# A change to a kernel

A Trainium2 kernel in raw Bass. Each change is traced through the code before it is run; then its result is given, and at the end why.

## The inputs

From the reference program:

~~~python
kernel_name = 'mk_seq_preln_d1_jaxref_r8_724a04'
_drawn_inputs = setup_inputs
def setup_inputs(seed: int=0):
    np.random.seed(seed)
    _w = jnp.asarray
    def _L0_attn_setup():
        import jax, jax.numpy as jnp
        import numpy as np
        B, S, D, H = (4, 1024, 128, 16)
        HD = D // H
        def elu_feature_map(x):
            return jax.nn.elu(x) + 1.0
        key = jax.random.key(seed)
        k1, k2, k3 = jax.random.split(key, 3)
        x = jax.random.normal(k1, (B, S, D), dtype=jnp.float32)
        w_qkv = jax.random.normal(k2, (3 * D, D), dtype=jnp.float32) * D ** (-0.5)
        w_out = jax.random.normal(k3, (D, D), dtype=jnp.float32) * D ** (-0.5)
        return {'x': x, 'w_qkv': w_qkv, 'w_out': w_out}
    _L0_attn_in = _L0_attn_setup()
    def _L0_ffn_setup():
        import jax, jax.numpy as jnp
        import numpy as np
        import math
        B, S, H, I, E = (4, 256, 128, 512, 8)
        TOP_K = 2
        CAPACITY_FACTOR = 1.25
        key = jax.random.key(seed)
        k1, k2, k3, k4, k5 = jax.random.split(key, 5)
        x = jax.random.normal(k1, (B, S, H), dtype=jnp.float32)
        W_router = jax.random.normal(k2, (E, H), dtype=jnp.float32) * (1.0 / math.sqrt(H))
        b_router = jnp.zeros((E,), dtype=jnp.float32)
        experts_inter = jax.random.normal(k3, (E, H, I), dtype=jnp.float32) * 0.02
        experts_out = jax.random.normal(k4, (E, I, H), dtype=jnp.float32) * 0.02
        return {'x': x, 'W_router': W_router, 'b_router': b_router, 'experts_inter': experts_inter, 'experts_out': experts_out}
    _L0_ffn_in = _L0_ffn_setup()
    _d = {'L0_attn_x': _L0_attn_in['x'], 'L0_attn_w_qkv': _L0_attn_in['w_qkv'], 'L0_attn_w_out': _L0_attn_in['w_out'], 'L0_ffn_W_router': _L0_ffn_in['W_router'], 'L0_ffn_b_router': _L0_ffn_in['b_router'], 'L0_ffn_experts_inter': _L0_ffn_in['experts_inter'], 'L0_ffn_experts_out': _L0_ffn_in['experts_out']}
    _x0 = _d['L0_attn_x']
    _d['L0_attn_x'] = jax.random.normal(jax.random.fold_in(jax.random.key(seed), 1), (8, 1024, 128), dtype=_x0.dtype)
    del _x0
    return _d
def setup_inputs(seed=0):
    import zlib
    import numpy as np
    out = dict(_drawn_inputs(seed))
    spreads = {'L0_ffn_b_router': (0.0, 0.8)}
    factors = {'L0_ffn_experts_inter': 2.682}
    for name, (base, spread) in spreads.items():
        noise = np.random.default_rng([zlib.crc32(name.encode()), seed]).standard_normal(out[name].shape)
        drawn = base * np.exp(spread * noise) if base else spread * noise
        out[name] = jnp.asarray(drawn.astype(out[name].dtype))
    for name, factor in factors.items():
        out[name] = (out[name] * factor).astype(out[name].dtype)
    return out
~~~

## The kernel

This version passes the check below. Parts that the changes do not touch are left out, as marked.

~~~python
from contextlib import ExitStack
import concourse.bass as bass
from concourse import mybir
F32 = mybir.dt.float32
F32R = mybir.dt.float32r
BF16 = mybir.dt.bfloat16
I32 = mybir.dt.int32
U32 = mybir.dt.uint32
ALU = mybir.AluOpType
ACT = mybir.ActivationFunctionType
AX = mybir.AxisListType
P = 128
HEADS = 16
TOP = 2
LN_EPS = 1e-5
NORM_MIN = 1e-6
ON_QUEUE = 16
# ... lines 18 to 46 left out
        ins.then_inc(self.sem, 1)
        return self.j
    def after(self, j):
        self.eng.wait_ge(self.sem, self.base + j)
    def link(self, ins):
        self.after(self.tick(ins))
    def end(self):
        assert self.j == self.per, (self.j, self.per)
def moe_layer(nc, x, w_qkv, w_out, w_router, b_router, w_inter, w_exp_out, out):
    NB, S, D = x.shape
    E, _, I = w_inter.shape
    TILES = S // P
    CH = 2
    TC = TILES // CH
    HD = D // HEADS
    CAP = -(-NB * S * 5 // (E * 4))
    ET = CAP // P
    PAIR = 2
    NCH = ET // PAIR
    IB = I // P
    PAY = D + 2 * E
    ROWS = NB * S * TOP
    ON = D + HEADS
    AHEAD = 2
    CHUNKS = E * NCH
# ... lines 72 to 78 stand in the diff
    HALF = TILES // 2
    QUARTERS = [(0, t, t + TILES // FIRST_SUMS) for t in range(0, TILES, TILES // FIRST_SUMS)]
    HALVES = [(r, t, t + HALF) for r in range(1, NB - 2) for t in (0, HALF)]
    ENDS = [(NB - 2, 0, TILES), (NB - 1, 0, HALF), (NB - 1, HALF, TILES)]
    PIECES = QUARTERS + HALVES + ENDS
    LOADS = [(0, 0, TILES)] + HALVES + ENDS
    LOAD_OF = [0] * FIRST_SUMS + [1 + k for k in range(len(LOADS) - 1)]
    STORES = [(0, t, t + HALF, FIRST_SUMS) for t in (0, HALF)] + [
        (r, lo, hi, FIRST_SUMS + 1 + k) for k, (r, lo, hi) in enumerate(HALVES + ENDS)]
    WIDE = 8
    COLD = (2,)
    assert D == P and CAP % P == 0 and ET % PAIR == 0 and TC * P == 512
    x_v = x.rearrange("b (p t) d -> b p t d", p=P)
    out_v = out.rearrange("b (p t) d -> b p t d", p=P)
    shares = nc.dram_tensor("shares", [ROWS, D], F32).ap()
    zeros_v = shares.rearrange("(b p t) d -> b p (t d)", b=NB, p=P)
    shares_v = shares.rearrange("(b p k t) d -> b p k t d", b=NB, p=P, k=TOP)
    places = nc.dram_tensor("places", [E * CAP, PAY], F32).ap()
    blank_v = places.rearrange("(e p t) c -> e p (t c)", e=E, p=P)
    places_v = places.rearrange("(e m p t) c -> e m p (t c)", e=E, m=NCH, p=P)
    w2_v = w_exp_out.rearrange("e (c p) h -> e p c h", p=P)
    with ExitStack() as ctx:
        def sb(name, shape, dt=F32):
            return ctx.enter_context(nc.sbuf_tensor(name, shape, dt))
        def sem(name):
            return ctx.enter_context(nc.semaphore(name))
        bank = [ctx.enter_context(nc.psum_tensor(f"bank{i}", [P, 512], F32)) for i in range(8)]
        ident = sb("ident", [P, P])
        ident_bf = sb("ident_bf", [P, P], BF16)
        before = sb("before", [P, P], BF16)
# ... lines 109 to 111 left out
        number_e = sb("number_e", [P, TILES, E])
# ... lines 113 to 118 left out
        xs = sb("xs", [P, NB, TILES, PAY])
        stats = sb("stats", [P, AHEAD + NB, 2 * TILES, 6])
        ln = sb("ln", [P, 2, 10, 2 * TILES])
        g_sb = sb("g_sb", [P, D + 1])
        gt_sb = sb("gt_sb", [P, D])
        kvn = sb("kvn", [P, ON])
        nrm = sb("nrm", [P, CH, TC * HEADS])
        rnrm = sb("rnrm", [P, CH, TC * HEADS])
        logit = sb("logit", [P, TILES, E])
        top_val = sb("top_val", [P, TILES, 8])
        top_idx = sb("top_idx", [P, TILES, 8], U32)
        expo = sb("expo", [P, TILES, E])
        with nc.sbuf_tensor("ends", [P, NB], F32) as ends, \
                nc.sbuf_tensor("key", [P, NB], F32) as key, \
                nc.sbuf_tensor("rank", [P, NB], F32) as rank:
            pass
        total = sb("total", [P, 3, TILES])
        chosen = sb("chosen", [P, TOP, TILES, E])
        with nc.sbuf_tensor("lower", [P, NB, NB], F32) as lower:
            pass
        either = sb("either", [P, TILES, E])
        taken = sb("taken", [P, E])
        base_m = sb("base_m", [P, TILES, E])
        with nc.sbuf_tensor("same", [P, NB, NB], F32) as same:
            pass
        over = sb("over", [P, TILES, E])
        place = sb("place", [P, TILES, E])
        place_k = sb("place_k", [P, TOP, TILES, E])
        with nc.sbuf_tensor("turn_end", [P, TURNS, NB], I32) as turn_end, \
                nc.sbuf_tensor("turn_of", [P, NB], I32) as turn_of:
            pass
        mask_bf = sb("mask_bf", [P, TILES, E], BF16)
        seen = sb("seen", [P, NB + 1, E], BF16)
        choice = sb("choice", [P, TOP, TILES])
        spot = sb("spot", [P, NB, TOP, TILES], I32)
        limit = sb("limit", [P, NCH])
        needs = sb("needs", [P, NCH, E], I32)
        rows = sb("rows", [P, E, PAIR, PAY])
        w2 = sb("w2", [P, 2, IB, D])
        row_tokens = sb("row_tokens", [P, KEPT, PAIR], I32)
        with nc.sbuf_tensor("pair_late", [P, NB - EARLY, TOP, TILES, D], F32) as pair_late:
            pass
        w1_hl = [sb(f"w1_{h}", [P, E, I], F32R) for h in ("hi", "lo")]
        with nc.sbuf_tensor("w_raw_t", [P, 4, P], F32) as w_raw_t:
            pass
        w2_hl = [sb(f"w2_{h}", [P, E, IB, D], F32R) for h in ("hi", "lo")]
        with nc.sbuf_tensor("x1t", [P, CH, 512], F32) as x1t:
            pass
        rt_hl = [sb(f"rt_{h}", [P, 2, PAIR * P], F32R) for h in ("hi", "lo")]
        with nc.sbuf_tensor("w_raw", [P, 4, P], F32) as w_raw:
            pass
        with nc.sbuf_tensor("short", [P, NCH, E, NB - 1], F32) as short, \
# ... lines 171 to 177 stand in the diff
            pass
        hid_hl = [sb(f"hid_{h}", [P, 2, IB, PAIR * P], F32R) for h in ("hi", "lo")]
        with nc.sbuf_tensor("empty", [P, ET, PAY], F32) as empty, \
                nc.sbuf_tensor("zeros", [P, TILES * TOP * D], F32) as zeros, \
                nc.sbuf_tensor("wr_raw", [E, P], F32) as wr_raw, \
                nc.sbuf_tensor("wr_raw_t", [P, E], F32) as wr_raw_t, \
                nc.sbuf_tensor("ones_f", [P, P], F32) as ones_f, \
                nc.sbuf_tensor("centre", [P, P], F32) as centre, \
                nc.sbuf_tensor("raise_bf", [1, P], BF16) as raise_bf:
            pass
        yo = sb("yo", [P, KEPT, PAIR, D])
        with nc.sbuf_tensor("picked", [P, TURNS + 1, NB, NB], F32) as picked, \
                nc.sbuf_tensor("reach", [P, NB, TURNS], F32) as reach, \
                nc.sbuf_tensor("sorted_f", [P, TURNS + 1, NB], F32) as sorted_f:
            pass
        with nc.sbuf_tensor("pair_early", [P, EARLY, TOP, TILES, D], F32) as pair_early:
            pass
        xn = sb("xn", [P, 2, TILES, D + 1])
        xt = sb("xt", [P, CH, 512])
        kx = sb("kx", [P, CH, 512])
        qx = sb("qx", [P, CH, 512])
        phik = sb("phik", [P, CH, 512])
        phiqt = sb("phiqt", [P, 2, CH, 512])
        on = sb("on", [P, CH, 512])
# ... lines 202 to 236 left out
        landed, limits_set, counts_made, needs_chain, needs_set, ends_chain, order_chain, order_set = (
            sem(s) for s in ("landed", "limits_set", "counts_made", "needs_chain", "needs_set", "ends_chain",
                             "order_chain", "order_set"))
        reach_chain = sem("reach_chain")
        rows_in = [sem(f"rows_in{e}") for e in range(E)]
# ... lines 242 to 250 left out
        pair_in = [sem(f"pair_in{n}") for n in range(len(LOADS))]
        pair_summed, out_ready, out_stored = sem("pair_summed"), sem("out_ready"), sem("out_stored")
        b_t0, b_t1, b_k, b_q, b_g, b_o0, b_o1, b_y = bank
# ... lines 254 to 273 left out
        def walk(rows, hidden, late, last):
            rows(0)
            for c in range(CHUNKS):
                if c + 1 < CHUNKS:
                    rows(c + 1)
# ... lines 279 to 283 left out
            last(CHUNKS - 2)
            late(CHUNKS - 1)
            last(CHUNKS - 1)
# ... lines 287 to 290 left out
        need_last = stats[:, 0].rearrange("p a b -> p (a b)")[:, 0:CHUNKS].bitcast(I32)
        block = ctx.enter_context(nc.Block())
        @block.sync
        def _(sp):
            def load_x(b):
                wait(sp, x_in[b.u], b.half * ON_QUEUE)
                sp.dma_start(xs[:, b.n, :, 0:D], x_v[b.n]).then_inc(x_in[b.u], ON_QUEUE)
            sp.dma_start(xs[:, 0, 0:HALF, 0:D], x_v[0][:, 0:HALF]).then_inc(x_first, ON_QUEUE)
            sp.dma_start(xs[:, 0, HALF:TILES, 0:D], x_v[0][:, HALF:TILES]).then_inc(x_in[0], ON_QUEUE)
            sp.dma_start(w_raw[:, 0:3, :], w_qkv.rearrange("(c p) d -> p c d", p=P)).then_inc(w_in, ON_QUEUE)
            sp.dma_start(w_raw[:, 3, :], w_out).then_inc(w_out_in, ON_QUEUE)
            sp.dma_start(wr_raw[:], w_router).then_inc(wr_raw_in, ON_QUEUE)
            sp.dma_start(bias_e[:], b_router.rearrange("(a e) -> a e", a=1).to_broadcast([P, E])).then_inc(wr_in, ON_QUEUE)
            load_x(Seq.fixed(1))
            with sp.Fori(1, NB // 2) as i:
                for u in range(2):
                    load_x(Seq(i * 2 + u, u, i))
            sp.wait_ge(empty_set, 2)
            for e in range(E):
                sp.dma_start(blank_v[e], empty[:].rearrange("p t c -> p (t c)")).then_inc(empty_stored, ON_QUEUE)
            def load_w2(e):
                wait(sp, w2_lo_ready, e - 1)
                sp.dma_start(w2[:, e % 2], w2_v[e]).then_inc(w2_in[e % 2], ON_QUEUE)
            load_w2(0)
            load_w2(1)
            for e in range(E):
                sp.dma_start(w1[:, e], w_inter[e]).then_inc(w1_in, ON_QUEUE)
            sp.wait_ge(zeros_set, 1)
            for b in range(NB):
                sp.dma_start(zeros_v[b], zeros[:]).then_inc(zeros_stored, ON_QUEUE)
            for e in range(2, E):
                load_w2(e)
            def read_turn(r):
                numbers.append(sp.value_load(turn_of[0:1, r:r + 1], min_val=0, max_val=NB - 1))
                landings.append([sp.value_load(turn_end[0:1, k, r:r + 1], min_val=PAIR * ON_QUEUE,
                                               max_val=CHUNKS // TURNS * (PAIR * ON_QUEUE)) for k in range(TURNS)])
            def load_pairs(n):
                r, lo, hi = LOADS[n]
                if r == EARLY and lo == 0:
                    sp.wait_ge(h_made, CHUNKS * 2)
                if lo == 0:
                    for k in range(TURNS):
                        sp.wait_ge(shared[k], landings[r][k])
                sp.dma_start(pair(r)[:, :, lo:hi], shares_v[numbers[r]][:, :, lo:hi]).then_inc(pair_in[n], ON_QUEUE)
# ... lines 335 to 354 stand in the diff
        def _(pool):
            g = nc.gpsimd
            g.memset(ident[:], 0.0).then_inc(const_z, 1)
            g.memset(before[:], 1.0).then_inc(const_z, 1)
            g.memset(head_mask[:], 1.0).then_inc(const_z, 1)
            g.memset(head_sel[:], 1.0).then_inc(const_z, 1)
            g.memset(ones_bf[:], 1.0).then_inc(const_done, 1)
            g.memset(ones_f[:], 1.0).then_inc(const_done, 1)
            pool.wait_ge(const_z, 4)
            g.affine_select(out=ident[:], in_=ident[:], compare_op=ALU.not_equal, fill=1.0, base=0,
                            pattern=[[-1, P]], channel_multiplier=1).then_inc(const_done, 1)
            g.affine_select(out=before[:], in_=before[:], compare_op=ALU.is_gt, fill=0.0, base=0,
                            pattern=[[1, P]], channel_multiplier=-1).then_inc(const_done, 1)
            g.affine_select(out=head_mask[:], in_=head_mask[:], compare_op=ALU.is_ge, fill=0.0, base=0,
                            pattern=[[-HD, HEADS], [0, HD]], channel_multiplier=1).then_inc(const_z, 1)
            g.affine_select(out=head_sel[:], in_=head_sel[:], compare_op=ALU.is_ge, fill=0.0, base=0,
                            pattern=[[-HD, HEADS]], channel_multiplier=1).then_inc(const_z, 1)
            pool.wait_ge(const_z, 6)
            g.affine_select(out=head_mask[:], in_=head_mask[:], compare_op=ALU.is_ge, fill=0.0, base=HD - 1,
                            pattern=[[HD, HEADS], [0, HD]], channel_multiplier=-1).then_inc(const_done, 1)
            g.affine_select(out=head_sel[:], in_=head_sel[:], compare_op=ALU.is_ge, fill=0.0, base=HD - 1,
                            pattern=[[HD, HEADS]], channel_multiplier=-1).then_inc(const_done, 1)
            g.iota(number_e[:], pattern=[[0, TILES], [1, E]], base=0, channel_multiplier=0,
                   allow_small_or_imprecise_dtypes=True).then_inc(const_done, 1)
# ... lines 379 to 382 left out
            g.iota(limit[:], pattern=[[PAIR * P, NCH]], base=PAIR * P, channel_multiplier=0,
# ... lines 384 to 386 left out
            g.memset(empty[:, :, D + E:PAY].bitcast(I32), ROWS).then_inc(empty_set, 1)
            pool.wait_ge(x_turned[0], 1)
            g.memset(zeros[:], 0.0).then_inc(zeros_set, 1)
            def arrived(b):
                pool.wait_ge(sent[b], FULL)
# ... lines 392 to 426 left out
            def send(b):
                for t in range(TILES):
# ... lines 429 to 432 left out
                    for k in range(TOP):
                        if t == 0 and k == 0:
                            pool.wait_ge(empty_stored, E * ON_QUEUE)
# ... lines 436 to 439 left out
                        g.indirect_dma_start(
                            out=places, out_offset=bass.IndirectOffsetOnAxis(ap=spot[:, b.n, k, t:t + 1], axis=0),
                            in_=xs[:, b.n, t, :], in_offset=None, bounds_check=E * CAP - 1,
                            oob_is_err=False).then_inc(sent[b.n % (NB - 1)], ON_QUEUE)
            for n in range(NB):
                send(Seq.fixed(n))
            pool.wait_ge(zeros_stored, NB * ON_QUEUE)
            for c in range(CHUNKS):
                wait(pool, shared[c % TURNS], c // TURNS * (PAIR * ON_QUEUE))
                pool.wait_ge(yo_ready, c + 1)
                pool.sem_inc(pool_going, 1)
                for k in range(PAIR):
                    g.indirect_dma_start(
                        out=shares,
                        out_offset=bass.IndirectOffsetOnAxis(ap=row_tokens[:, c % KEPT, k:k + 1], axis=0),
                        in_=yo[:, c % KEPT, k, :], in_offset=None, bounds_check=ROWS - 1,
                        oob_is_err=False).then_inc(shared[c % TURNS], ON_QUEUE)
            for k in range(TURNS):
                pool.wait_ge(shared[k], CHUNKS // TURNS * (PAIR * ON_QUEUE))
            pool.wait_ge(sent[0], 2 * FULL)
        @block.tensor
        def _(pe):
            mm, turn = nc.tensor.matmul, nc.tensor.transpose
            pe.wait_ge(const_done, 8)
            pe.wait_ge(w_in, ON_QUEUE)
            for c in range(4):
                if c == 3:
                    pe.wait_ge(w_out_in, ON_QUEUE)
                ins = turn(b_t0[:, c * P:(c + 1) * P], w_raw[:, c, :], ident[:])
            ins.then_inc(w_turned, 1)
            pe.wait_ge(wr_raw_in, ON_QUEUE)
            turn(b_t1[:, 0:E], wr_raw[:], ident[0:E, 0:E]).then_inc(wr_turned, 1)
# ... lines 472 to 477 left out
            def turn_x(s, c):
                pe.wait_ge(xn_ready, s.n * CH + (c + 1))
                wait(pe, x1t_ready[c], s.n - 1)
                for k in range(TC):
                    ins = turn(b_t[c][:, k * P:(k + 1) * P], xn[:, s.u, c * TC + k, 0:D], ident[:])
# ... lines 483 to 505 left out
            def turn_g(s):
                pe.wait_ge(g_kept, s.n + 1)
                turn(b_g[:, GT0:GT0 + P], g_sb[:, 0:D], ident[:]).then_inc(g_turned, 1)
# ... lines 509 to 520 left out
            def turn_o(s, c):
# ... lines 522 to 524 left out
                for k in range(TC):
                    ins = turn(b_t[c][:, k * P:(k + 1) * P], on[:, c, k * P:(k + 1) * P], ident[:])
# ... lines 527 to 537 left out
            def turn_x1(s, c):
                pe.wait_ge(x1_ready, s.n * CH + (c + 1))
                wait(pe, ot_ready[c], s.n + 1)
                for k in range(TC):
                    ins = turn(b_t[c][:, k * P:(k + 1) * P], xs[:, s.n, c * TC + k, 0:D], ident[:])
# ... lines 543 to 568 left out
            def centre_w1(e):
                if e == 0:
                    pe.wait_ge(w1_in, E * ON_QUEUE)
# ... lines 572 to 654 left out
                do(make_y, 1, 0)
                do(make_k, 0, 1)
                do(turn_o, 1, 1)
                do(make_g, 0, 0)
                if t == NB:
                    keep_clock(5, b_o1)
                do(make_y, 1, 1)
                do(turn_x1, 1, 0)
                if t == NB:
                    centre_w1(6)
                do(make_q, 0, 1)
                do(make_g, 0, 1)
            for k in range(HEAD_WARM[0]):
                turn(b_o1[:, 0:P], ident[:], ident[:])
            lift_weights()
            pe.wait_ge(wr_kept, 1)
            mm(b_y[:, 0:E], ones_f[:], wr_raw_t[:], start=True, stop=True).then_inc(wr_summed, 1)
            for k in range(HEAD_WARM[1]):
                turn(b_o1[:, 0:P], ident[:], ident[:])
            head()
            run(pe, step, 2, NB + 1, (NB + 2, NB + 2))
            def products(out, weights, moving):
                terms = [(w[a], x[b]) for w, x in zip(weights, moving) for a, b in ((0, 0), (0, 1), (1, 0))]
                for j, (w, x) in enumerate(terms):
# ... lines 679 to 692 stand in the diff
                if c == 1:
                    pe.wait_ge(needs_set, 1)
                pe.wait_ge(rt_lo_ready, c + 1)
                for i in range(IB):
                    ins = products(bank[2 + 2 * v + i // 2][:, (i % 2) * 256:(i % 2) * 256 + PAIR * P],
                                   [[w[:, e, i * P:(i + 1) * P] for w in w1_hl]], [[r[:, v, :] for r in rt_hl]])
# ... lines 699 to 705 stand in the diff
                    pe.wait_ge(places_read, NB)
                pe.wait_ge(h_lo_ready, c * 2 + 2)
                wait(pe, yo_ready, c - 1)
                products(bank[6 + v][:, 0:PAIR * P],
                         [[w[:, e, i, :] for w in w2_hl] for i in range(IB)],
                         [[h[:, v, i, :] for h in hid_hl] for i in range(IB)]).then_inc(e_made, 1)
            def turn_y(c):
                v = c % 2
                pe.wait_ge(yt_ready, c + 1)
                for k in range(PAIR):
                    ins = turn(bank[6 + v][:, 256 + k * P:256 + (k + 1) * P], yt[:, v, k * P:(k + 1) * P], ident[:])
                ins.then_inc(y_turned, 1)
            walk(turn_rows, hidden, expert_out, turn_y)
        @block.scalar
        def _(act):
            f = nc.scalar.activation
            def first_norm(s, c):
                if c == 0:
                    act.wait_ge(ln_ready, s.n + 1)
                    wait(act, g_made, s.n - 1)
                elif isinstance(s.n, int) and s.n == 0:
                    act.wait_ge(half_normed, 1)
                    act.wait_ge(xn_ready, 1)
                    act.sem_inc(xn_ready, 1)
# ... lines 730 to 773 left out
            def w2_hi(e):
                act.wait_ge(w2_in[e % 2], (e // 2 + 1) * ON_QUEUE)
# ... lines 776 to 838 left out
                do(first_norm, 0, 0)
                do(keep_xt, 0, 0)
                do(exp_logits, 2)
                w2_hi(t - 2)
                do(first_norm, 0, 1)
            nc.scalar.preload_act_table_set("natural_log_exp_and_others")
            act.wait_ge(ones_set, 1)
            head()
            run(act, step, 3, NB + 1, (NB + 2, NB + 2))
            def split_rows(c):
                v = c % 2
                act.wait_ge(r_turned, c + 1)
                wait(act, h_made, c * 2 - 2)
                nc.scalar.copy(rt_hl[0][:, v, :], bank[v][:, 0:PAIR * P]).then_inc(rt_hi_ready, 1)
            def relu(c):
                v = c % 2
                for h in range(2):
                    act.wait_ge(h_made, c * 2 + h + 1)
                    if h == 0:
                        wait(act, e_made, c - 1)
                    f(hid_hl[0][:, v, 2 * h:2 * h + 2, :].rearrange("p i n -> p (i n)"), bank[2 + 2 * v + h][:],
                      ACT.Relu).then_inc(h_hi_ready, 1)
            def keep_yt(c):
                v = c % 2
# ... lines 863 to 871 stand in the diff
                    out_numbers.append(act.value_load(turn_of[0:1, c - READ_AT:c - READ_AT + 1], min_val=0, max_val=NB - 1))
            def store_out(n):
                r, lo, hi, sums = STORES[n]
                act.wait_ge(out_ready, sums)
# ... lines 876 to 882 stand in the diff
            v = nc.vector
            v.memset(xn[:, :, :, D:D + 1], 1.0)
            v.memset(seen[:], 0.0)
            v.memset(stats[:], 0.0)
            v.memset(minus_one[:], -1.0)
            v.memset(raise_bf[:], 1.0 / (LIFT * D))
            v.memset(taken[:], 0.0).then_inc(ones_set, 1)
            spread_links = Chain(dve, spread_chain, 3, -AHEAD)
            newton_links = Chain(dve, newton_chain, 4, -AHEAD)
            o_links, choose_links, weigh_links, place_links = (
                Chain(dve, c, n) for c, n in ((o_chain, 4 * CH), (choose_chain, 4), (weigh_chain, 4), (place_chain, 4)))
            def first_stats(*numbers):
                for s in map(Seq.fixed, numbers):
                    if s.n == 0:
                        dve.wait_ge(x_first, ON_QUEUE)
                    else:
                        dve.wait_ge(x_in[s.u], (s.half + 1) * ON_QUEUE)
                    for k in range(TILES):
                        if s.n == 0 and k == HALF:
                            dve.wait_ge(x_in[0], ON_QUEUE)
                        ins = v.bn_stats(stats[:, s.n, TILES + k, :], xs[:, s.n, k, 0:D])
                    ins.then_inc(stats1_ready, 1)
            def spread(s):
                wait(dve, xn_ready, (s.n + 1) * CH)
# ... lines 907 to 910 left out
                v.tensor_tensor(r[:, 3, :], st[:, :, 2], st[:, :, 5], ALU.add)
                halves = ch.tick(v.tensor_tensor(r[:, 1, :], st[:, :, 1], st[:, :, 4], ALU.subtract))
                v.tensor_tensor(r[:, 0, :], st[:, :, 1], st[:, :, 4], ALU.add)
                ch.after(halves)
                ch.link(v.tensor_tensor(r[:, 1, :], r[:, 1, :], r[:, 1, :], ALU.mult))
                ch.link(v.scalar_tensor_tensor(out=r[:, 3, :], in0=r[:, 1, :], scalar=D / 4.0, in1=r[:, 3, :],
                                               op0=ALU.mult, op1=ALU.add))
                ch.end()
                v.tensor_scalar(r[:, 4, :], r[:, 3, :], 1.0 / D, LN_EPS, ALU.mult, ALU.add).then_inc(var_ready, 1)
            def newton(s):
# ... lines 921 to 923 left out
                ch.link(v.tensor_tensor(r[:, 7, :], r[:, 6, :], r[:, 6, :], ALU.mult))
                ch.link(v.scalar_tensor_tensor(out=r[:, 7, :], in0=r[:, 7, :], scalar=-0.5, in1=r[:, 4, :],
                                               op0=ALU.mult, op1=ALU.mult))
                ch.link(v.scalar_tensor_tensor(out=r[:, 8, :], in0=r[:, 7, :], scalar=1.5, in1=r[:, 6, :],
                                               op0=ALU.add, op1=ALU.mult))
                ch.link(v.scalar_tensor_tensor(out=r[:, 9, :], in0=r[:, 0, :], scalar=-0.5, in1=r[:, 8, :],
                                               op0=ALU.mult, op1=ALU.mult))
                ch.end()
                v.tensor_scalar(r[:, 9, :], r[:, 9, :], LIFT, None, ALU.add).then_inc(ln_ready, 1)
# ... lines 933 to 942 left out
            def mask_kv(s):
                dve.wait_ge(kv_made, s.n + 1)
                wait(dve, o_made, s.n * CH)
                v.tensor_tensor(kvn[:, 0:D], b_g[:, KV0:KV0 + P], head_mask[:].rearrange("p h j -> p (h j)"),
                                ALU.mult)
                v.tensor_scalar(kvn[:, D:ON], head_sel[:], g_sb[:, D:D + 1], None, ALU.mult).then_inc(kvn_ready, 1)
            def normalise_o(s, c):
# ... lines 950 to 966 left out
                for h in range(2):
# ... lines 968 to 970 left out
                    ins = v.tensor_tensor(
                        on[:, c, h * 256:(h + 1) * 256].rearrange("p (k h j) -> p k h j", k=2, j=HD),
                        src.rearrange("p k (h j) -> p k h j", j=HD), r.to_broadcast([P, 2, HEADS, HD]), ALU.mult)
                ins.then_inc(o_ready, 1)
            def residual(s, c):
                dve.wait_ge(y_made, s.n * CH + (c + 1))
                half = xs[:, s.n, c * TC:(c + 1) * TC, 0:D]
                v.tensor_tensor(half, b_y[:].rearrange("p (t d) -> p t d", d=D), half, ALU.add).then_inc(x1_ready, 1)
# ... lines 979 to 987 left out
            def choose(s):
# ... lines 989 to 992 left out
                v.tensor_tensor(logit[:], b_y[:, 0:TILES * WIDE * E].rearrange("p (t e) -> p t e", e=WIDE * E)[:, :, 0:E],
                                wide(ln[:, s.u, 8, 0:TILES]), ALU.mult).then_inc(logits_kept, 1)
                dve.wait_ge(logits_kept, s.n + 1)
                ch.link(v.tensor_tensor(logit[:], logit[:], bcast_e(bias_e), ALU.add))
# ... lines 997 to 1004 left out
                ch.link(v.tensor_tensor(
                    chosen[:], number_e[:].rearrange("p (a t) e -> p a t e", a=1).to_broadcast([P, TOP, TILES, E]),
# ... lines 1007 to 1009 left out
                v.tensor_tensor(either[:], chosen[:, 0], chosen[:, 1], ALU.add)
            def weigh(s):
                dve.wait_ge(exps, s.n + 1)
                weight, number = xs[:, s.n, :, D:D + E], xs[:, s.n, :, D + E:PAY].bitcast(I32)
                ch = weigh_links
                ch.begin(s)
                summed = ch.tick(v.tensor_reduce(total[:, 0, :], expo[:], AX.X, ALU.add))
                v.scalar_tensor_tensor(out=number, in0=chosen[:, 1], scalar=float(TILES), in1=wide(pair_id[:, s.n, :]),
                                       op0=ALU.mult, op1=ALU.add)
                ch.after(summed)
                ch.link(v.reciprocal(total[:, 1, :], total[:, 0, :]))
                ch.link(v.tensor_tensor(total[:, 2, :], total[:, 1, :], ln[:, s.u, 8, 0:TILES], ALU.mult))
                v.tensor_tensor(weight, expo[:], wide(total[:, 2, :]), ALU.mult)
                wait(dve, pos_made, s.n)
                v.scalar_tensor_tensor(out=mask_bf[:], in0=expo[:], scalar=0.0, in1=either[:],
                                       op0=ALU.is_gt, op1=ALU.mult).then_inc(mask_ready, 1)
                dve.wait_ge(mask_ready, s.n + 1)
                ch.link(v.scalar_tensor_tensor(out=base_m[:], in0=mask_bf[:], scalar=-FAR, in1=base_e[:],
                                               op0=ALU.mult, op1=ALU.add))
                ch.end()
            def find_places(s):
# ... lines 1031 to 1034 left out
                ch.tick(v.tensor_scalar(over[:], pos, float(CAP), FAR, ALU.is_ge, ALU.mult))
                v.tensor_tensor(place[:], pos, base_m[:], ALU.add).then_inc(places_read, 1)
                dve.wait_ge(places_read, s.n + 1)
                moved = ch.tick(v.tensor_tensor(place[:], place[:], over[:], ALU.add))
                v.tensor_reduce(taken[:], mask_bf[:].rearrange("p t e -> p e t"), AX.X, ALU.add)
                ch.after(moved)
                ch.link(v.tensor_tensor(
                    place_k[:].rearrange("p k t e -> p k (t e)"), chosen[:].rearrange("p k t e -> p k (t e)"),
                    place[:].rearrange("p (a t) e -> p a (t e)", a=1).to_broadcast([P, TOP, TILES * E]), ALU.mult))
                v.tensor_tensor(seen[:, s.n + 1], seen[:, s.n], taken[:], ALU.add)
                ch.link(v.tensor_reduce(choice[:], place_k[:], AX.X, ALU.add))
                ch.end()
                v.tensor_copy(spot[:, s.n], choice[:]).then_inc(spots_ready, 1)
            def keep_weights():
# ... lines 1049 to 1051 left out
                v.tensor_copy(ident_bf[:], ident[:])
                v.tensor_scalar(centre[:], ident[:], -1.0 / D, None, ALU.add).then_inc(centre_set, 1)
# ... lines 1054 to 1060 left out
            def half_norm():
                dve.wait_ge(ln_ready, 1)
                for j in range(TC, TILES):
                    ins = v.tensor_scalar(xn[:, 0, j, 0:D], xs[:, 0, j, 0:D], ln[:, 0, 8, TILES + j:TILES + j + 1],
                                          ln[:, 0, 9, TILES + j:TILES + j + 1], ALU.mult, ALU.add)
                ins.then_inc(half_normed, 1)
            def centre_router():
                dve.wait_ge(wr_in, ON_QUEUE)
                dve.wait_ge(payload_ids, 1)
                dve.wait_ge(wr_summed, 1)
                v.scalar_tensor_tensor(out=wr_t[:], in0=b_y[:, 0:E], scalar=-1.0 / D, in1=wr_raw_t[:],
                                       op0=ALU.mult, op1=ALU.add).then_inc(wr_centred, 1)
# ... lines 1073 to 1107 left out
                return v.tensor_tensor(out, x, hi.bitcast(F32), ALU.subtract)
            def w1_lo(e):
                dve.wait_ge(w1_hi_ready, e + 1)
                low(w1_hl[1][:, e], w1_bank(e)[:], w1_hl[0][:, e]).then_inc(w1_lo_ready, 1)
            def w2_lo(e):
                dve.wait_ge(w2_hi_ready, e + 1)
                low(w2_hl[1][:, e], w2[:, e % 2], w2_hl[0][:, e]).then_inc(w2_lo_ready, 1)
            def find_needs():
                dve.wait_ge(limits_set, 1)
                dve.wait_ge(counts_made, 1)
                v.tensor_tensor(
                    short[:], b_g[:, 0:(NB - 1) * E].rearrange("p (a b e) -> p a e b", a=1, e=E).to_broadcast([P, NCH, E, NB - 1]),
                    limit[:].rearrange("p (m a b) -> p m a b", a=1, b=1).to_broadcast([P, NCH, E, NB - 1]),
                    ALU.is_lt).then_inc(needs_chain, 1)
                dve.wait_ge(needs_chain, 1)
                v.tensor_reduce(late[:], short[:], AX.X, ALU.add).then_inc(needs_chain, 1)
                dve.wait_ge(needs_chain, 2)
                v.tensor_scalar(needs[:], late[:], 1.0, float(NB - 1), ALU.add, ALU.min)
                v.tensor_scalar(late[:], late[:], float(NB - 2), float(3 - NB), ALU.max, ALU.add).then_inc(needs_chain, 1)
                dve.wait_ge(needs_chain, 3)
                v.tensor_scalar(need_last, late[:].rearrange("p m e -> p (m e)"), float(FULL), None,
                                ALU.mult).then_inc(needs_set, 1)
            def find_ends():
                v.memset(last_chunk[:, NB - 1], 1.0)
# ... lines 1132 to 1146 stand in the diff
                dve.wait_ge(reach_chain, 1)
# ... lines 1148 to 1159 stand in the diff
                dve.wait_ge(order_chain, 1)
                v.tensor_tensor(lower[:], key[:].rearrange("p (a b) -> p a b", a=1).to_broadcast([P, NB, NB]),
                                key[:].rearrange("p (b a) -> p b a", a=1).to_broadcast([P, NB, NB]),
                                ALU.is_lt).then_inc(order_chain, 1)
                dve.wait_ge(order_chain, 2)
                v.tensor_reduce(rank[:], lower[:], AX.X, ALU.add).then_inc(order_chain, 1)
                dve.wait_ge(order_chain, 3)
                v.tensor_tensor(same[:], rank[:].rearrange("p (a b) -> p a b", a=1).to_broadcast([P, NB, NB]),
                                number_e[:].rearrange("p t e -> p e t"), ALU.is_equal).then_inc(order_chain, 1)
            def sort_sequences():
                dve.wait_ge(order_chain, 4)
                dve.wait_ge(reach_chain, 3)
                v.tensor_tensor(picked[:, 0:TURNS],
                                same[:].rearrange("p (a r) b -> p a r b", a=1).to_broadcast([P, TURNS, NB, NB]),
                                reach[:].rearrange("p b (k a) -> p k a b", a=1).to_broadcast([P, TURNS, NB, NB]), ALU.mult)
                v.tensor_tensor(picked[:, TURNS], same[:], number_e[:], ALU.mult).then_inc(order_chain, 1)
                dve.wait_ge(order_chain, 5)
                v.tensor_reduce(sorted_f[:], picked[:], AX.X, ALU.add).then_inc(order_chain, 1)
                dve.wait_ge(order_chain, 6)
                v.tensor_scalar(turn_end[:], sorted_f[:, 0:TURNS], float(PAIR * ON_QUEUE // TURNS), None, ALU.mult)
                v.tensor_copy(turn_of[:], sorted_f[:, TURNS]).then_inc(order_set, 1)
            def add_shares(n):
                r, lo, hi = PIECES[n]
                dve.wait_ge(pair_in[LOAD_OF[n]], ON_QUEUE)
                total_x = pair(r)[:, 0, lo:hi]
                v.tensor_tensor(total_x, xs[:, sum_numbers[r], lo:hi, 0:D], total_x, ALU.add).then_inc(pair_summed, 1)
                dve.wait_ge(pair_summed, n + 1)
                v.tensor_tensor(total_x, total_x, pair(r)[:, 1, lo:hi], ALU.add).then_inc(out_ready, 1)
# ... lines 1188 to 1216 left out
                    w1_lo(5)
                do(phi_q, 0, 0)
                do(phi_k, 0, 1)
                do(residual, 1, 1)
                do(spread, 1, first=-AHEAD)
                do(newton, 1, first=-AHEAD)
                if t == NB + 1:
                    w1_lo(7)
                do(phi_q, 0, 1)
            sum_numbers = []
            dve.wait_ge(ones_set, 1)
            head()
            run(dve, step, 2, NB + 1, (NB + 2, NB + 2))
            def split_rows(c):
                w = c % 2
                dve.wait_ge(rt_hi_ready, c + 1)
                low(rt_hl[1][:, w, :], bank[w][:, 0:PAIR * P], rt_hl[0][:, w, :]).then_inc(rt_lo_ready, 1)
            def relu(c):
                w = c % 2
                if c == 0:
                    find_ends()
                for h in range(2):
                    dve.wait_ge(h_hi_ready, c * 2 + h + 1)
                    hi, lo = (x[:, w, 2 * h:2 * h + 2, :].rearrange("p i n -> p (i n)") for x in hid_hl)
# ... lines 1241 to 1256 stand in the diff
                elif c == 4:
                    sort_sequences()
                elif 0 <= c - READ_AT < NB:
                    if c == READ_AT:
                        dve.wait_ge(order_set, 1)
                    sum_numbers.append(dve.value_load(turn_of[0:1, c - READ_AT:c - READ_AT + 1], min_val=0, max_val=NB - 1))
                elif FIRST_AT <= c < FIRST_AT + FIRST_SUMS:
                    add_shares(c - FIRST_AT)
            walk(split_rows, relu, lambda c: None, weigh_out)
            for n in range(FIRST_SUMS, len(PIECES)):
                add_shares(n)
_INS = ["L0_attn_x", "L0_attn_w_qkv", "L0_attn_w_out", "L0_ffn_W_router", "L0_ffn_b_router",
        "L0_ffn_experts_inter", "L0_ffn_experts_out"]
_OUTS = [((8, 1024, 128), "float32")]
def kernel(**inputs):
    import numpy as _np
    import concourse.bacc as _bacc
    from concourse import mybir as _mybir
    from concourse.bass_utils import run_bass_kernel_spmd as _run
    nc = _bacc.Bacc("TRN2", target_bir_lowering=False, num_devices=1)
    arrays, args = {}, []
    for name in _INS:
        a = _np.ascontiguousarray(inputs[name])
        arrays[f"in_{name}_dram"] = a
# ... lines 1281 to 1288 left out
~~~

## The check

Each version is built for the chip and then run in the instruction-level simulator with its race detector on. The run must end, and the outputs must be finite and agree with the reference within bounds. A version can fail by a data race, a semaphore race, a deadlock, NaN or inf, wrong values, a read of memory that it has not written, or a refusal by the build. The simulator fills memory that was never written with NaN and refuses most reads of bytes that still belong to an earlier tile.

## Change 1, to the kernel above

~~~diff
--- before.py
+++ after.py
@@ -72,7 +72,10 @@
     KEPT = 16
     TURNS = 4
     READ_AT = 20
-    FIRST_AT = (NCH - 1) * E - 1
+    GROUP = E // 2
+    ORDER = [(m, e) for m in range(NCH - 2) for e in range(E)] + [
+        (m, g + e) for g in (0, GROUP) for m in (NCH - 2, NCH - 1) for e in range(GROUP)]
+    FIRST_AT = CHUNKS - GROUP
     FULL = TILES * TOP * 16
     EARLY = 4
     FIRST_SUMS = 4
@@ -171,7 +174,9 @@
                 nc.sbuf_tensor("late", [P, NCH, E], F32) as late, \
                 nc.sbuf_tensor("not_full", [P, NB, E], F32) as not_full, \
                 nc.sbuf_tensor("last_chunk", [P, NB, E], F32) as last_chunk, \
-                nc.sbuf_tensor("last_of", [P, NB], F32) as last_of:
+                nc.sbuf_tensor("last_of", [P, NB], F32) as last_of, \
+                nc.sbuf_tensor("group", [P, NB, E], F32) as group, \
+                nc.sbuf_tensor("in_end", [P, NB, E], F32) as in_end:
             pass
         yt = sb("yt", [P, 2, PAIR * P])
         with nc.sbuf_tensor("w1", [P, E, I], F32) as w1:
@@ -335,20 +340,18 @@
             numbers, landings = [], []
             sp.wait_ge(needs_set, 1)
             for c in range(CHUNKS):
-                m, e = divmod(c, E)
+                m, e = ORDER[c]
                 wait(sp, yo_ready, c - E + 1)
                 early = sp.value_load(needs[0:1, m, e:e + 1], min_val=1, max_val=NB - 1)
-                latest = sp.value_load(need_last[0:1, c:c + 1], min_val=FULL, max_val=2 * FULL)
+                latest = sp.value_load(need_last[0:1, m * E + e:m * E + e + 1], min_val=FULL, max_val=2 * FULL)
                 sp.wait_ge(landed, early)
                 sp.wait_ge(sent[0], latest)
-                sp.dma_start(rows[:, e].rearrange("p t c -> p (t c)"), places_v[e, m]).then_inc(rows_in[e], ON_QUEUE)
+                sp.dma_start(rows[:, c % E].rearrange("p t c -> p (t c)"), places_v[e, m]).then_inc(rows_in[c % E], ON_QUEUE)
                 if 0 <= c - READ_AT < NB:
                     if c == READ_AT:
                         sp.wait_ge(order_set, 1)
                     read_turn(c - READ_AT)
-                if c == FIRST_AT + 4:
-                    load_pairs(0)
-            for n in range(1, len(LOADS)):
+            for n in range(len(LOADS)):
                 load_pairs(n)
             sp.wait_ge(out_stored, len(STORES) * ON_QUEUE)
         @block.gpsimd
@@ -679,14 +682,14 @@
                     ins = mm(out, w, x, start=(j == 0), stop=(j == len(terms) - 1))
                 return ins
             def turn_rows(c):
-                e, v = c % E, c % 2
-                pe.wait_ge(rows_in[e], (c // E + 1) * ON_QUEUE)
+                u, v = c % E, c % 2
+                pe.wait_ge(rows_in[u], (c // E + 1) * ON_QUEUE)
                 wait(pe, rt_lo_ready, c - 1)
                 for k in range(PAIR):
-                    ins = turn(bank[v][:, k * P:(k + 1) * P], rows[:, e, k, 0:D], ident[:])
+                    ins = turn(bank[v][:, k * P:(k + 1) * P], rows[:, u, k, 0:D], ident[:])
                 ins.then_inc(r_turned, 1)
             def hidden(c):
-                e, v = c % E, c % 2
+                e, v = ORDER[c][1], c % 2
                 if c == 0:
                     keep_clock(12, b_o1)
                     pe.wait_ge(w1_lo_ready, E)
@@ -699,7 +702,7 @@
                     if i % 2:
                         ins.then_inc(h_made, 1)
             def expert_out(c):
-                e, v = c % E, c % 2
+                e, v = ORDER[c][1], c % 2
                 if c == 0:
                     pe.wait_ge(w2_lo_ready, E)
                 if c == 1:
@@ -863,9 +866,6 @@
                 act.wait_ge(e_made, c + 1)
                 wait(act, y_turned, c - 1)
                 nc.scalar.copy(yt[:, v, :], bank[6 + v][:, 0:PAIR * P]).then_inc(yt_ready, 1)
-                if c == FIRST_AT + 6:
-                    store_out(0)
-                    store_out(1)
                 if 0 <= c - READ_AT < NB:
                     if c == READ_AT:
                         act.wait_ge(order_set, 1)
@@ -876,7 +876,7 @@
                 act.dma_start(out_v[out_numbers[r]][:, lo:hi], pair(r)[:, 0, lo:hi]).then_inc(out_stored, ON_QUEUE)
             out_numbers = []
             walk(split_rows, relu, keep_yt, lambda c: None)
-            for n in range(2, len(STORES)):
+            for n in range(len(STORES)):
                 store_out(n)
         @block.vector
         def _(dve):
@@ -1132,15 +1132,23 @@
                 v.tensor_reduce(last_chunk[:, 0:NB - 1], short[:].rearrange("p m e b -> p b e m"), AX.X,
                                 ALU.add).then_inc(ends_chain, 1)
                 v.memset(not_full[:, 0], 1.0)
+                v.tensor_scalar(group[:], number_e[:], float(GROUP), float(GROUP), ALU.is_ge, ALU.mult)
                 v.tensor_copy(not_full[:, 1:NB], short[:, NCH - 1].rearrange("p e b -> p b e"))
                 dve.wait_ge(ends_chain, 1)
                 v.tensor_scalar(last_chunk[:], last_chunk[:], 1.0, -float(E), ALU.max, ALU.mult).then_inc(ends_chain, 1)
                 dve.wait_ge(ends_chain, 2)
+                v.tensor_scalar(in_end[:], last_chunk[:], float(-E), float(-GROUP), ALU.is_ge, ALU.mult)
+                v.scalar_tensor_tensor(out=group[:], in0=last_chunk[:], scalar=float(-2 * E), in1=group[:],
+                                       op0=ALU.is_ge, op1=ALU.mult).then_inc(ends_chain, 1)
+                dve.wait_ge(ends_chain, 3)
                 v.scalar_tensor_tensor(out=last_chunk[:], in0=last_chunk[:], scalar=float(CHUNKS + 1),
-                                       in1=number_e[:], op0=ALU.add, op1=ALU.add).then_inc(ends_chain, 1)
-                dve.wait_ge(ends_chain, 3)
+                                       in1=number_e[:], op0=ALU.add, op1=ALU.add)
+                v.tensor_tensor(group[:], group[:], in_end[:], ALU.add).then_inc(ends_chain, 1)
+                dve.wait_ge(ends_chain, 4)
+                v.tensor_tensor(last_chunk[:], last_chunk[:], group[:], ALU.add).then_inc(ends_chain, 1)
+                dve.wait_ge(ends_chain, 5)
                 v.tensor_tensor(last_chunk[:], last_chunk[:], not_full[:], ALU.mult).then_inc(ends_chain, 1)
-                dve.wait_ge(ends_chain, 4)
+                dve.wait_ge(ends_chain, 6)
                 v.tensor_reduce(reach[:], last_chunk[:].rearrange("p b (h k) -> p b k h", k=TURNS), AX.X,
                                 ALU.max).then_inc(reach_chain, 1)
                 v.tensor_reduce(last_of[:], last_chunk[:], AX.X, ALU.max).then_inc(ends_chain, 1)
@@ -1148,12 +1156,12 @@
                 turn_number = number_e[:, :, 0:TURNS]
                 v.scalar_tensor_tensor(out=reach[:], in0=turn_number, scalar=1.0, in1=reach[:], op0=ALU.add,
                                        op1=ALU.max).then_inc(reach_chain, 1)
-                dve.wait_ge(ends_chain, 5)
+                dve.wait_ge(ends_chain, 7)
                 v.tensor_scalar(ends[:], last_of[:], 1.0, None, ALU.max).then_inc(ends_chain, 1)
                 dve.wait_ge(reach_chain, 2)
                 v.scalar_tensor_tensor(out=reach[:], in0=reach[:], scalar=float(TURNS - 1), in1=turn_number, op0=ALU.add,
                                        op1=ALU.subtract).then_inc(reach_chain, 1)
-                dve.wait_ge(ends_chain, 6)
+                dve.wait_ge(ends_chain, 8)
                 v.scalar_tensor_tensor(out=key[:], in0=ends[:], scalar=float(NB), in1=number_e[:, 0, :],
                                        op0=ALU.mult, op1=ALU.add).then_inc(order_chain, 1)
             def rank_sequences():
@@ -1241,16 +1249,16 @@
                     v.scalar_tensor_tensor(out=lo, in0=bank[2 + 2 * w + h][:], scalar=0.0, in1=hi.bitcast(F32),
                                            op0=ALU.max, op1=ALU.subtract).then_inc(h_lo_ready, 1)
             def weigh_out(c):
-                e, w, r = c % E, c % 2, c % KEPT
+                e, u, w, r = ORDER[c][1], c % E, c % 2, c % KEPT
                 if c == 0:
                     dve.wait_ge(empty_stored, E * ON_QUEUE)
                     dve.wait_ge(zeros_stored, NB * ON_QUEUE)
                 wait(dve, shared[c % TURNS], ((c - KEPT) // TURNS + 1) * (PAIR * ON_QUEUE))
                 dve.wait_ge(y_turned, c + 1)
-                v.tensor_copy(row_tokens[:, r], rows[:, e, :, D + E + e:D + E + e + 1].rearrange("p t a -> p (t a)").bitcast(I32))
+                v.tensor_copy(row_tokens[:, r], rows[:, u, :, D + E + e:D + E + e + 1].rearrange("p t a -> p (t a)").bitcast(I32))
                 for k in range(PAIR):
                     ins = v.tensor_scalar(yo[:, r, k, :], bank[6 + w][:, 256 + k * P:256 + (k + 1) * P],
-                                          rows[:, e, k, D + e:D + e + 1], None, ALU.mult)
+                                          rows[:, u, k, D + e:D + e + 1], None, ALU.mult)
                 ins.then_inc(yo_ready, 1)
                 if c == 2:
                     rank_sequences()
~~~

### Trace

1. The diff in order.
   - Constants: GROUP and ORDER are new, and FIRST_AT changes.
   - SBUF: `group` and `in_end`, each [P, NB, E] F32, join the with-block that precedes `yt`.
   - SP: chunk c loads (m, e) = ORDER[c] into slot c % E, counted on rows_in[c % E]. The need_last index becomes m*E+e, and load_pairs(0) moves after the loop.
   - PE: turn_rows uses slot u; hidden and expert_out take e from ORDER.
   - ACT: store_out(0) and store_out(1) move after the walk.
   - DVE find_ends: `group`/`in_end` arithmetic, with ends_chain growing from 6 to 8.
   - DVE weigh_out: slot u for the rows, e for the columns.

2. Constants. CAP = 8*1024*5/32 = 1280, ET = 10, NCH = 5, CHUNKS = 40, GROUP = 4. ORDER has 24 entries for m = 0..2. Then 24..27 are (3, 0..3), 28..31 are (4, 0..3), 32..35 are (3, 4..7) and 36..39 are (4, 4..7). That is 40 entries, each pair once. FIRST_AT = 36, against 31 before.

3. Row slots. At c = 0 the slot is 0; at c = 28 the slot is 4 with (4, 0); at c = 39 the slot is 7 with (4, 7). Is a slot refilled while it is still read? SP has `wait(sp, yo_ready, c - E + 1)`, so at c = 28 it needs yo_ready 21, which is weigh_out(20), the last reader of slot 4. PE's wait `rows_in[u], (c // E + 1) * ON_QUEUE` counts the same slot: each slot gets five loads, one in flight at a time. The payload columns `D + E + e` and `D + e` keep the real expert, and the weights `w1_hl`, `w2_hl` take ORDER's e. This closes.

4. SP waits. need_last is a flat view of `late` in (m, e) order, so m*E+e is right. `landed` and `sent[0]` waits are thresholds that do not depend on the order of the chunks. This closes.

5. Position arithmetic. After the max/mult instruction last_chunk = -8*sc with m = 5 - sc, and the old position+1 is 41 - 8*sc + e = 8m + e + 1. The new order needs +4 for m = 3, e >= 4; -4 for m = 4, e < 4; and 0 otherwise. `in_end` is -4 where last_chunk >= -8 (m = 4). `group` becomes 4 where last_chunk >= -16 and e >= 4. The sum gives m = 4, e = 2: -4, position 30; m = 4, e = 6: 0, position 38; m = 3, e = 5: +4, position 33; m = 2: 0. All match ORDER. The shifts are multiples of TURNS = 4, so c % 4 == e % 4 still holds and `reach` by turn stays correct.

6. Chain counts. The reduce brings ends_chain to 1, the mult to 2, the STT on `group` to 3, the add of `in_end` to 4, the add into last_chunk to 5, not_full to 6, last_of to 7 and ends to 8. The waits ask for 1, 2, 3, 4, 5, 6, 7, 8 in that order. Does the in-place STT on last_chunk after wait 3 overtake the two readers? The increment to 3 sits on the second reader, and VectorE is strict FIFO by the Trainium skill's PSUM page. The first write of `group` has no increment of its own, but it precedes the mult whose increment to 2 is waited for before `group` is read. The scalars and dtypes are plain fp32. This closes.

7. First sums. At weigh_out(36) DVE has already issued `yo_ready` for 0..36, then waits pair_in[0]. SP's last row load needs only yo_ready 32, so it reaches load_pairs(0). That waits for landings[0], the earliest-ending sequence. Could it end at position 37 or later? The first sequence supplies at most 1024 rows per expert, so it lies within m <= 3 (limit 4*256 = 1024); its largest position is 35. If each expert gets fewer than 1024 of them, the smallest `ends` is therefore at most 36 as position+1, and Pool can send those chunks. PIECES 0..3 are all r = 0. No deadlock here. Stores moved to the tail of ACT wait only for out_ready, and out_stored still totals len(STORES).

8. Space and aliasing of the new tensors. The with-blocks with `pass` free their bytes again, so the next tensor takes the same address: `yt` starts where `short` starts. Per partition:
   - short: 5*8*7*4 = 1120, bytes 0..1120
   - late: 160, to 1280
   - not_full: 256, to 1536
   - last_chunk: 256, to 1792
   - last_of: 32, to 1824
   - group: 256, to 2080
   - in_end: 256, to 2336

   `yt` is [2, 256] F32 = 2048 bytes, 0..2048. Before the change the scratch ended at 1824, inside `yt`. Next come `w1` (freed at once) and `hid_hl`, so `hid_hi` starts at 2048. Now the last 32 bytes of `group` (b = 7) and all of `in_end` lie in `hid_hi`, at its bytes 0..288.

9. Who writes those bytes and when? `w1` also covers them, but PE's reads of it end before w1_lo_ready reaches E, and DVE itself makes that count before the walk. `hid_hi` is written by ACT's relu(0), h = 0: `hid_hl[0][:, v, 2 * h:2 * h + 2, :]` with v = 0, which is its first 2*256*4 = 2048 bytes. It therefore covers the overlap.

10. Is ACT's write ordered after find_ends? DVE calls `find_ends()` at the head of relu(0), before `dve.wait_ge(h_hi_ready, ...)`. ACT's write waits only `h_made >= 1`; `wait(act, e_made, -1)` is no real wait. h_made 1 comes from PE's hidden(0), which waits w1_lo_ready and `rt_lo_ready >= 1`. That increment comes from DVE's split_rows(0), issued before find_ends. The `needs_set` wait is at c == 1 and comes from find_needs, not find_ends. So no increment made in or after find_ends leads to ACT's first relu. Lines 279 to 283 of walk are left out, but the callbacks' own waits are printed, and none of those ahead of ACT's first relu waits for find_ends.

11. Was the old scratch safe by a different edge? ACT writes `yt` in keep_yt(0) after e_made 1, which PE makes after `h_lo_ready >= 2`, which DVE makes after find_ends. That edge covers bytes 0..2048 only. For the bytes from 2048 up there is no such edge, so DVE's write and read of `in_end` and the tail of `group` stand against ACT's write of `hid_hi` with nothing between them. If ACT wins, positions are corrupted; if DVE is late, hidden values are overwritten.

12. Weighing. Reordering, semaphore counts and landing positions hold. The fault is the growth of the scratch from 1824 to 2336 bytes over a 2048-byte `yt`, reaching into `hid_hi`. The pair is unordered on every schedule, so the race detector is the first to meet it, in chunk 0; wrong values would be only a later effect. The forecast is a data race.

Verdict before the run: it fails with a data race (chance of passing: 6 in 100).

### Result

The version read memory that it had not written, or went out of bounds.

~~~text
RuntimeError: Attempt to read data for sbuf tensor group (id: 70) accessed memory that's potentially conflicting with
  - hid_hi (line 105, 
~~~

## Trying a fix

Steps 8 to 11 found this fault. The refused read is of `group`, whose bytes 2048 to 2080 in the scratch run past `yt` into `hid_hi`, the tensor the message names before it is cut. `in_end` lies there whole.

~~~diff
--- before.py
+++ after.py
@@ -175,7 +175,5 @@
                 nc.sbuf_tensor("not_full", [P, NB, E], F32) as not_full, \
                 nc.sbuf_tensor("last_chunk", [P, NB, E], F32) as last_chunk, \
-                nc.sbuf_tensor("last_of", [P, NB], F32) as last_of, \
-                nc.sbuf_tensor("group", [P, NB, E], F32) as group, \
-                nc.sbuf_tensor("in_end", [P, NB, E], F32) as in_end:
+                nc.sbuf_tensor("last_of", [P, NB], F32) as last_of:
             pass
         yt = sb("yt", [P, 2, PAIR * P])
@@ -194,5 +192,7 @@
         with nc.sbuf_tensor("picked", [P, TURNS + 1, NB, NB], F32) as picked, \
                 nc.sbuf_tensor("reach", [P, NB, TURNS], F32) as reach, \
-                nc.sbuf_tensor("sorted_f", [P, TURNS + 1, NB], F32) as sorted_f:
+                nc.sbuf_tensor("sorted_f", [P, TURNS + 1, NB], F32) as sorted_f, \
+                nc.sbuf_tensor("group", [P, NB, E], F32) as group, \
+                nc.sbuf_tensor("in_end", [P, NB, E], F32) as in_end:
             pass
         with nc.sbuf_tensor("pair_early", [P, EARLY, TOP, TILES, D], F32) as pair_early:
~~~

The old scratch ends at 1824 again, inside `yt`. Beside `sorted_f` the two tensors take bytes 1568 to 2080, inside the 8256 bytes of `xn`, and `reach` is already written there in `find_ends`. `pair_early` loads follow `order_set`. No permanent address moves and no count changes. The remaining risk is a fault in the new order or the later sums that the refused read hid; the arithmetic of both checks out. Chance of passing: 88 in 100.

The patched version passed the check.

The run confirms that moving `group` and `in_end` beside `sorted_f` ends the refused read, and no second fault showed; the patched version was not run on a chip. The patch cures the fault: the two tensors no longer share bytes with `hid_hi`. The two hunks are halves of one move and were tested together. No wait is added, and the new order of chunks and the moved sums and stores stay.

## Why change 1 failed

The deciding rule is the check's own: the simulator refuses most reads of bytes that belong to another tile. Before the change the scratch fitted inside `yt`, whose first write comes after `find_ends()` through `h_lo_ready` and `e_made`. No printed wait gives `hid_hi` such an edge. A chip can be harmed too: unordered writes to the same bytes could corrupt the chunk positions or the hidden values, as the code shows.

The trace in hindsight. Step 12 went wrong in saying "the race detector is the first to meet it". It did not weigh the check's own line that the simulator "refuses most reads of bytes that still belong to an earlier tile". Step 8 had already shown two named tensors on the same bytes. `group` is written and read by several DVE instructions while ACT's relu(0) is free to write `hid_hi`, so a refused read was a likely first report.

Step 4 also misnames a tensor: `need_last` is a view of `stats`, not of `late`. `find_needs` writes the values of `late`, times `FULL`, into it in (m, e) order, so the index `m * E + e` is still right.

Steps 8 to 11 hold. The patched version leaves the order, the position arithmetic and the chain counts of steps 2 to 7 as they were, and it passed, so no fault shows there.

To carry over. When scratch tensors join a with-block whose bytes later tensors reuse, add up the block against the first tensor placed over it and find the wait that orders each further tensor reached. An unordered overlap of two named tensors can be reported as a refused read, not a race.
